# A change to a kernel

A Trainium2 kernel in raw Bass. Each change is traced through the code before it is run; then its result is given, and at the end why.

## The inputs

From the reference program:

~~~python
kernel_name = 'mk_perceiver_d4_seqx_r8_a6d029'
~~~

The reference program's inputs, by name, type and shape:

~~~text
x: float32 [32, 32, 128]
ctx_1024: float32 [32, 257, 128]
fside_Bx16xSxS2_0: float32 [32, 16, 32, 257]
mask_BxS2_bk1: bool [32, 257]
L0_xattn_Wk: float32 [128, 128]
L0_xattn_Wv: float32 [128, 128]
L0_xattn_bv: float32 [128]
L0_xattn_Wq: float32 [128, 128]
L0_xattn_bq: float32 [128]
L0_xattn_Wo: float32 [128, 128]
L0_xattn_bo: float32 [128]
L0_attn_Wq: float32 [128, 128]
L0_attn_Wk: float32 [128, 128]
L0_attn_Wv: float32 [128, 128]
L0_attn_Wg: float32 [128, 128]
L0_attn_Wo: float32 [128, 128]
L0_attn_gamma: float32 [128]
L0_attn_beta: float32 [128]
L0_ffn_Wg: float32 [128, 8]
L0_ffn_Ws1: float32 [128, 256]
L0_ffn_Ws3: float32 [128, 256]
L0_ffn_Ws2: float32 [256, 128]
L0_ffn_We1: float32 [8, 128, 256]
L0_ffn_We3: float32 [8, 128, 256]
L0_ffn_We2: float32 [8, 256, 128]
L1_xattn_Wq: float32 [128, 1024]
L1_xattn_Wkv: float32 [128, 2048]
L1_xattn_Wo: float32 [1024, 128]
L1_xattn_bo: float32 [128]
L1_attn_wq: float32 [128, 128]
L1_attn_wk: float32 [32, 128]
L1_attn_wv: float32 [32, 128]
L1_attn_wo: float32 [128, 128]
L1_ffn_gate_w: float32 [128, 4]
L1_ffn_gate_b: float32 [4]
L1_ffn_dp_w1: float32 [128, 64]
L1_ffn_dp_b1: float32 [64]
L1_ffn_dp_w2: float32 [64, 1]
L1_ffn_dp_b2: float32 [1]
L1_ffn_ew1: float32 [4, 128, 256]
L1_ffn_eb1: float32 [4, 256]
L1_ffn_ew2: float32 [4, 256, 128]
L1_ffn_eb2: float32 [4, 128]
L2_xattn_Wq: float32 [128, 128]
L2_xattn_Wk: float32 [128, 128]
L2_xattn_Wv: float32 [128, 128]
L2_xattn_Wo: float32 [128, 128]
L2_xattn_W1: float32 [512, 128]
L2_xattn_b1: float32 [512]
L2_xattn_W2: float32 [128, 512]
L2_xattn_b2: float32 [128]
L2_xattn_g1: float32 [128]
L2_xattn_be1: float32 [128]
L2_xattn_g2: float32 [128]
L2_xattn_be2: float32 [128]
L2_attn_Wq: float32 [128, 128]
L2_attn_bq: float32 [128]
L2_attn_Wk: float32 [128, 128]
L2_attn_bk: float32 [128]
L2_attn_Wv: float32 [128, 128]
L2_attn_bv: float32 [128]
L2_attn_Wo: float32 [128, 128]
L2_attn_bo: float32 [128]
L2_attn_rel_bias: float32 [32, 16]
L2_attn_W1: float32 [128, 128]
L2_attn_b1: float32 [128]
L2_attn_W2: float32 [128, 128]
L2_attn_b2: float32 [128]
L2_ffn_Wg: float32 [4, 128, 4]
L2_ffn_bg: float32 [4, 4]
L2_ffn_W1: float32 [4, 128, 512]
L2_ffn_b1: float32 [4, 512]
L2_ffn_W2: float32 [4, 512, 128]
L2_ffn_b2: float32 [4, 128]
L3_xattn_Wq: float32 [128, 128]
L3_xattn_bq: float32 [128]
L3_xattn_Wk: float32 [128, 128]
L3_xattn_bk: float32 [128]
L3_xattn_Wv: float32 [128, 128]
L3_xattn_bv: float32 [128]
L3_xattn_Wo: float32 [128, 128]
L3_xattn_bo: float32 [128]
L3_attn_W_qkv: float32 [384, 128]
L3_attn_W_proj: float32 [128, 128]
L3_attn_b_proj: float32 [128]
L3_attn_ln_gamma: float32 [128]
L3_attn_ln_beta: float32 [128]
L3_attn_spatial_centers: float32 [128, 2]
L3_ffn_U1: float32 [128, 32]
L3_ffn_V1: float32 [32, 512]
L3_ffn_b1: float32 [512]
L3_ffn_U2: float32 [512, 32]
L3_ffn_V2: float32 [32, 128]
L3_ffn_b2: float32 [128]
~~~

## The kernel

This version passes the check below. Parts that the changes do not touch are left out, as marked.

~~~python
from contextlib import ExitStack
import concourse.bass as bass
from concourse import mybir
F32 = mybir.dt.float32
I32 = mybir.dt.int32
ALU = mybir.AluOpType
ACT = mybir.ActivationFunctionType
AX = mybir.AxisListType.X
P = 128
B = 32
S = 32
NT = B * S // P
TOK = B * S
KEYS = 257
KPAD = 260
H = 16
HG = 4
DK = 8
# ... lines 19 to 24 left out
def weight_plan():
    groups = {
# ... lines 27 to 39 left out
    at, spans = 0, {}
# ... lines 41 to 47 left out
SPANS, WTOTAL = weight_plan()
# ... lines 49 to 53 left out
COLS = {"l0x_bq": 0, "l0x_bv": 1, "l3x_bq": 2, "l3x_bk": 3, "l2a_b1": 4, "l1f_dpb1": 5, "l3x_bv": 6,
# ... lines 55 to 64 left out
    def up(self, name, k=1):
        self.n[name] = self.n.get(name, 0) + k
        return self.value(name)
# ... lines 68 to 81 left out
def perceiver(nc, ctxT, ctxN, fside, mask, wpack, wrows, l1x_w, units, relb, x_in, out):
    ctx = ExitStack()
    with ctx:
# ... lines 85 to 88 left out
        X = sb("X", [P, NT, P])
        XN = sb("XN", [P, NT, P])
        XNT = sb("XNT", [P, TOK])
        Y = sb("Y", [P, NT, P])
        Z = sb("Z", [P, NT, P])
        ZT = sb("ZT", [P, TOK])
        OT = sb("OT", [P, TOK])
        ACC = sb("ACC", [P, NT, P])
        ACCB = sb("ACCB", [P, NT, P])
# ... lines 98 to 102 left out
        SM = sb("SM", [P, 1456])
        AR = sb("AR", [P, 18432])
        MK = sb("MK", [P, 3, B], I32)
        PS = ctx.enter_context(nc.psum_tensor("PS", [P, 8, 512], F32))
        PSF = PS[:, :, :].rearrange("p b n -> p (b n)")
        def w(name):
            a, n = SPANS[name]
            return W[:, a:a + n]
# ... lines 111 to 121 left out
        ident = w("ident")
# ... lines 123 to 144 left out
        sig = {n: ctx.enter_context(nc.semaphore(n)) for n in names}
# ... lines 146 to 195 left out
        c_q = ar(0, TOK)
        c_un = [ar(512 * half, 512) for half in range(2)]
        c_vc = ar(1024, TOK)
        c_kb = ar(2048, 4096)
# ... lines 200 to 212 left out
        second = SM[:, 728:736]
# ... lines 214 to 224 left out
        flat = lambda a: a[:, :, :].rearrange("p t n -> p (t n)")
# ... lines 226 to 245 left out
        def _(sp):
# ... lines 247 to 350 left out
            for hh, ready in enumerate(("out_a", "out_d")):
                sp.wait_ge(sig[ready], 1)
# ... lines 353 to 355 left out
        def _(pe):
            seen = Tally(pe)
            bank = lambda k: PS[:, k, :]
            def turn(src, ready="norm"):
                for t in range(NT):
# ... lines 361 to 363 left out
                    elif ready and t % 4 == 0:
                        pe.wait_ge(sig[ready], seen.up(ready))
# ... lines 366 to 371 left out
            def x_written(hh, k):
                pe.wait_ge(sig[("x_half_a", "x_half_d")[hh]], k)
            def carry(src):
                for hh in range(2):
                    pe.matmul(bank(6 + hh), ident, flat(src)[:, 512 * hh:512 * hh + 512], start=True, stop=False,
                              skip_group_check=True)
# ... lines 378 to 394 left out
                def up(q, hh, first=False):
                    if hh == 0:
                        pe.wait_ge(sig[f"unit_landed{q}"], seen.up(f"unit_landed{q}", 16))
                    for c in range(2):
                        if not first:
                            pe.wait_ge(sig["h_ready"], seen.up("h_ready"))
                        m = pe.matmul(bank(2 * c), WB[:, q, 128 * c:128 * c + 128],
                                      src[:, 512 * hh:512 * hh + 512], start=True, stop=True)
                        if gated:
                            m = pe.matmul(bank(2 * c + 1), WB[:, q, UNIT + 128 * c:UNIT + 128 * c + 128],
                                          src[:, 512 * hh:512 * hh + 512], start=True, stop=True)
                        m.then_inc(sig["up_ready"], 1)
# ... lines 407 to 457 left out
            pe.transpose(PS[:, 7, 0:32], c_last, ident[0:32, 0:32]).then_inc(sig["last_turned"], 1)
# ... lines 459 to 508 left out
            for t in range(NT):
# ... lines 510 to 513 left out
                m = pe.matmul(bank((t + 4) % 8), XNT[:, P * t:P * t + P], w("l0a_qkvg"), start=True, stop=True)
# ... lines 515 to 517 left out
            for hh in range(2):
                m = pe.matmul(bank(hh), w("blockones"), lk[:, 4 * hh:4 * hh + 4, 128:256], start=True, stop=True)
            m.then_inc(sig["l0a_ksum"], 1)
            def weight_products(m_out):
                for odd in range(2):
                    r = slice(64 * odd, 64 * odd + 64)
# ... lines 524 to 541 left out
            x_written(0, 2)
# ... lines 543 to 548 left out
            ff("l0f", XNT, second=True)
# ... lines 550 to 560 left out
            def y_s(k, first):
# ... lines 562 to 567 left out
                for c in range(2):
                    m = pe.matmul(bank(1 + c), c_T[k][:, P * c:P * c + P], rhs, start=True, stop=True)
                m.then_inc(sig["ys_ready"], 1)
            def y_l(first):
                if not first:
                    pe.wait_ge(sig["yl_clip"], seen.up("yl_clip"))
                for k in range(4):
                    m = pe.matmul(PS[32 * k:32 * k + 32, 3, :], c_lastT,
                                  y_Q[:, k, :, :].rearrange("p h n -> p (h n)"), start=True, stop=True,
                                  skip_group_check=True)
                m.then_inc(sig["yl_mm"], 1)
            def y_lt():
                pe.wait_ge(sig["yl_copied"], seen.up("yl_copied"))
                for g in range(HG):
                    m = pe.transpose(PS[:, 3, P * g:P * g + P], y_S[:, P * g:P * g + P], ident)
                m.then_inc(sig["yl_turned"], 1)
            def y_t(k):
# ... lines 585 to 587 left out
                for g in range(HG):
                    m = pe.transpose(PS[:, 6, P * g:P * g + P], y_U[:, g, :], ident)
                m.then_inc(sig["yt_ready"], 1)
            def y_u(k):
                q = k % 2
                pe.wait_ge(sig["yexp"], seen.up("yexp"))
                for g in range(HG):
# ... lines 595 to 637 left out
            seen.up("yclip")
            seen.up("yl_clip")
            pe.wait_ge(sig["bias_ready"], 2)
            pe.matmul(bank(6), ident, flat(X)[:, 0:512], start=True, stop=False, skip_group_check=True)
            pe.wait_ge(sig["yo_taken"], seen.up("yo_taken"))
            def second_half(hh):
# ... lines 644 to 675 stand in the diff
                    for h in range(4):
                        m = pe.matmul(PS[32 * h:32 * h + 32, 6 + half, 32 * i:32 * i + 32]
                                      .rearrange("p (g d) -> p g d", g=HG),
                                      source(16 * half + i), by_head[:, h], start=True, stop=True,
                                      skip_group_check=True)
                m.then_inc(sig["cv_ready"], 1)
            def c_turn(u, to=None):
                pe.wait_ge(sig["c_exp"], seen.up("c_exp"))
                for tt in range(4):
                    m = pe.transpose(PS[:, u if to is None else to, P * tt:P * tt + P], c_p[u][:, P * tt:P * tt + P],
                                     ident)
                m.then_inc(sig["c_turned"], 1)
            def c_pair_bias(half):
                for i in range(16):
                    tt, b = i // 4, i % 4
                    for g in range(HG):
                        at = P * (16 * half + i) + 32 * g
                        pe.matmul(PS[32 * g:32 * g + 32, 2 + half, 32 * i:32 * i + 32], c_vb[:, at:at + 32],
                                  c_rt[:, P * tt + 32 * b:P * tt + 32 * b + 32], start=True, stop=True,
                                  skip_group_check=True)
            def c_weigh(u):
# ... lines 697 to 700 left out
                for i in range(16):
                    tt, b = i // 4, i % 4
                    for v in (u, u + 1):
                        g = v % 4
                        at = P * (16 * half + i) + 32 * g
                        m = pe.matmul(PS[32 * g:32 * g + 32, 4 * half, 32 * i:32 * i + 32], c_vb[:, at:at + 32],
                                      c_pt[v][:, P * tt + 32 * b:P * tt + 32 * b + 32], start=True, stop=True,
                                      skip_group_check=True)
                if u % 4 == 2:
                    m.then_inc(sig["c_values"], 1)
            def c_turn_sums(half):
                pe.wait_ge(sig["c_rec"], seen.up("c_rec"))
                pe.transpose(PS[0:64, 4 * half + 1, 0:P], c_sum[half], ident).then_inc(sig["c_rec_turned"], 1)
            def c_spread(half):
# ... lines 715 to 717 left out
                for tt in range(4):
                    m = pe.matmul(PS[:, 4 * half + 1, P * tt:P * tt + P], c_select[0:64, P * tt:P * tt + P],
                                  c_recT[half][0:64, :], start=True, stop=True, skip_group_check=True)
                m.then_inc(sig["c_spread"], 1)
            def out_taken(hh):
                pe.wait_ge(sig["c_out"], seen.up("c_out"))
            def fill(hh, src):
                pe.matmul(bank(6 + hh), ident, flat(src)[:, 512 * hh:512 * hh + 512], start=True, stop=False,
                          skip_group_check=True)
            def project_half(hh, weight):
                for t in range(4 * hh, 4 * hh + 4):
                    m = pe.matmul(PS[:, 6 + hh, P * (t % 4):P * (t % 4) + P], OT[:, P * t:P * t + P], weight,
# ... lines 730 to 759 stand in the diff
                c_turn(5)
                c_spread(0)
                c_turn(6, 2)
                if bias:
                    pe.wait_ge(sig["bias_ready"], bias)
                fill(0, X)
# ... lines 766 to 780 stand in the diff
                    m = pe.transpose(PS[:, 0, P * tt:P * tt + P], r_table[:, P * tt:P * tt + P], ident)
                m.then_inc(sig["bias_turned"], 1)
# ... lines 783 to 794 stand in the diff
                c_turn(3)
                c_weigh(0)
                c_turn(4)
                c_weigh(2)
                c_pair_bias(0)
                c_turn_sums(0)
                c_turn(5)
                c_spread(0)
                c_turn(6)
                c_weigh(4)
                c_turn(7)
                c_pair_bias(1)
# ... lines 807 to 813 stand in the diff
            x_written(0, 4)
            for t in range(NT):
                if t % 4 == 0:
                    half_taken(t // 4)
                m = pe.matmul(PS[:, 6, 4 * t:4 * t + 4], XNT[:, P * t:P * t + P], w("l1f_gate"),
# ... lines 819 to 824 left out
            x_written(1, 4)
# ... lines 826 to 829 left out
            ff("l1f", XNT, second=True)
            def cross(kname, vname, biased, src, bias=None):
# ... lines 832 to 852 left out
                def x_turn(q, pair, last=False):
                    if biased or last or pair:
                        pe.wait_ge(sig["xexp"], seen.up("xexp", 2))
                    for c in range(2):
                        for g in (2 * pair, 2 * pair + 1):
                            m = pe.transpose(PS[:, 6 + pair, 256 * c + P * (g % 2):256 * c + P * (g % 2) + P],
                                             x_p[q][:, g, P * c:P * c + P], ident)
                    m.then_inc(sig["xpt_ready"], 1)
                def x_pv(k, first=False, last=False):
# ... lines 862 to 869 left out
                    for g in range(HG):
                        pe.matmul(PS[32 * g:32 * g + 32, 1, 384:448], sel,
                                  x_m[q][:, g, :, :].rearrange("p a f -> p (a f)"), start=True, stop=True,
                                  skip_group_check=True)
                    for c in range(2):
                        for g in range(HG):
                            m = pe.matmul(PS[32 * g:32 * g + 32, 1, 256:384], x_v[k][:, c, 32 * g:32 * g + 32],
                                          x_pt[:, c, P * g:P * g + P], start=(c == 0), stop=(c == 1),
                                          skip_group_check=True)
# ... lines 879 to 897 left out
                if biased:
                    pe.wait_ge(sig["rows_landed"], 16)
                    for k, name in enumerate(("l2x_g1", "l2x_be1")):
                        pe.transpose(PS[:, 7, P + P * k:2 * P + P * k], row(name), ident)
# ... lines 902 to 938 left out
            out_taken(0)
            out_taken(1)
# ... lines 941 to 988 left out
        def _(act):
            seen = Tally(act)
            def f(o, i, fn=ACT.Identity, **k):
                return act.activation(o, i, fn, **k)
            def prepare(fn):
                f(SM[:, 592:593], ident[:, 0:1], fn).then_inc(sig["act_ran"], 1)
                act.wait_ge(sig["act_ran"], seen.up("act_ran"))
# ... lines 996 to 1013 left out
            def turned(dst, then=None, carried=False, **affine):
                act.wait_ge(sig["turned"], seen.up("turned"))
                seen.up("turned")
                f(dst[:, 0:512], PS[:, 0, :], **affine).then_inc(sig["turned_a"], 1)
                act.wait_ge(sig["turned_a"], seen.up("turned_a"))
                if carried:
                    act.copy(flat(X)[:, 0:512], PS[:, 6, :]).then_inc(sig["x_half_a"], 1)
                    act.wait_ge(sig["x_half_a"], seen.up("x_half_a"))
                if then:
                    prepare(then)
# ... lines 1024 to 1072 left out
            f(l0_qp, PSF[:, 2048:3072], scale=float(P) ** -0.5).then_inc(sig["l0s_q_ready"], 1)
# ... lines 1074 to 1093 left out
            for hh in range(2):
                t4 = slice(4 * hh, 4 * hh + 4)
                b4 = slice(4 - 4 * hh, 8 - 4 * hh)
                act.wait_ge(sig["l0a_mm"], seen.up("l0a_mm", 4))
                f(le[:, t4, :], PS[:, b4, 0:256], ACT.Exp).then_inc(sig["act_ran"], 1)
                act.wait_ge(sig["act_ran"], seen.up("act_ran"))
# ... lines 1100 to 1104 left out
            def weight_products(m_out):
                dst, scale = ((y_A, float(DH1) ** -0.5), (y_M, 1.0))[m_out]
                for k in range(4):
                    act.wait_ge(sig["y_w_ready"], seen.up("y_w_ready"))
                    f(dst[:, 4 * k:4 * k + 4, :], PS[:, 2 + k, :].rearrange("p (h n) -> p h n", h=4),
                      scale=scale).then_inc(sig["y_w_taken"], 1)
# ... lines 1111 to 1174 left out
                      {k: 1 for k in ("yo_ready", "yl_mm", "yl_copied", "yl_clip", "yl_exp")}, lambda i: y_chunk())
            y_chunk(last=True)
            y_t(2, False)
            y_t(3, False)
            seen.up("ys_ready", 4)
            seen.up("yu_ready", 2)
            seen.up("yl_ready", 4)
            seen.up("yo_ready")
            def c_keys(half, heads, ready=None):
                if ready:
# ... lines 1185 to 1192 stand in the diff
                act.wait_ge(sig["c_shift"], seen.up("c_shift"))
                f(c_p[u], c_p[u], ACT.Exp).then_inc(sig["c_exp"], 1)
                act.wait_ge(sig["c_exp"], seen.up("c_exp"))
            def c_turned(u, at=None):
                act.wait_ge(sig["c_turned"], seen.up("c_turned"))
                act.copy(c_pt[u], PS[:, u if at is None else at, :]).then_inc(sig["c_pt_taken"], 1)
                act.wait_ge(sig["c_pt_taken"], seen.up("c_pt_taken"))
# ... lines 1200 to 1203 left out
            def c_weighed(half):
                act.wait_ge(sig["c_values"], seen.up("c_values"))
                act.copy(c_un[half], PS[:, 4 * half, :]).then_inc(sig["c_un_taken"], 1)
                act.wait_ge(sig["c_un_taken"], seen.up("c_un_taken"))
            def c_values(half):
                act.wait_ge(sig["cv_ready"], seen.up("cv_ready"))
                act.copy(c_vc[:, 512 * half:512 * half + 512], PS[:, 6 + half, :]).then_inc(sig["cv_taken"], 1)
                act.wait_ge(sig["cv_taken"], seen.up("cv_taken"))
            def self_attention(scale, second_norm=False):
                norm(carried_tile, XN)
                turned(XNT[:, :])
                if second_norm:
                    act.wait_ge(sig["second_var"], 1)
# ... lines 1217 to 1237 stand in the diff
                c_turned(3)
                c_exp(5)
                c_turned(4)
                c_weighed(0)
                c_sums(0)
                c_exp(6)
# ... lines 1244 to 1249 left out
            self_attention(float(DK) ** -0.5)
# ... lines 1251 to 1257 left out
            f(g_z[:, 2, :], g_z[:, 1, :], ACT.Exp, scale=-1.0).then_inc(sig["gate_act"], 1)
# ... lines 1259 to 1265 left out
            def cross(bk):
# ... lines 1267 to 1278 left out
                def x_exp(q, g):
                    if g % 2 == 0:
                        act.wait_ge(sig["xmax"], seen.up("xmax"))
                    src, scale = (PS[:, 2 + g, 0:KEYS], 1.0) if bk else (x_s[q][:, g, :], -1.0)
                    f(x_p[q][:, g, :], src, ACT.Exp, bias=x_neg[q][:, g:g + 1], scale=scale,
                      accum_out=x_sum[q][:, g:g + 1]).then_inc(sig["xexp"], 1)
                    act.wait_ge(sig["xexp"], seen.up("xexp"))
                def x_four(first=False, last=False):
                    for k in range(4):
# ... lines 1288 to 1291 left out
                        for g in range(HG):
# ... lines 1293 to 1304 left out
            turned(ZT[:, :], LAYERS_FF["l2x"][1], scale=z_scale, bias=z_shift)
# ... lines 1306 to 1320 left out
            act.copy(c_rt, PS[:, 0, :]).then_inc(sig["bias_taken_r"], 1)
            act.wait_ge(sig["bias_taken_r"], 1)
            act.wait_ge(sig["pair_landed"], 16 * H)
            dst = c_kb[:, 0:2048].rearrange("p (n h m c) -> p h n m c", n=16, h=4, m=2)
            of = pair_part(1)[:, 0:32, :].rearrange("p (n m) c -> p n m c", m=2)
            for h in (0, 1):
                name = "ck_taken" if h else "act_ran"
                f(dst[:, h], of, scale=w("mask4")[:, h:h + 1]).then_inc(sig[name], 1)
                act.wait_ge(sig[name], seen.up(name))
            act.copy(c_q[:, 512:1024].rearrange("p (m c) -> p m c", c=H), pair_part(0)[:, 32:64, :])                .then_inc(sig["pair_q"], 1)
            act.wait_ge(sig["pair_q"], 1)
            c_values(0)
            c_values(1)
# ... lines 1334 to 1363 left out
            self_attention(float(DK) ** -0.5, True)
# ... lines 1365 to 1373 left out
            act.copy(flat(X)[:, 0:512], PS[:, 6, :]).then_inc(sig["out_a"], 1)
            act.wait_ge(sig["out_a"], 1)
        @block.vector
        def _(dve):
# ... lines 1378 to 1390 left out
            def first_shift():
                dve.wait_ge(sig["std_ready"], seen.up("std_ready"))
                dve.reciprocal(SD[:, 1, 0:4], SD[:, 0, 0:4]).then_inc(sig["dve_ran"], 1)
# ... lines 1394 to 1397 left out
            def second_tiles(src, dst):
                dve.wait_ge(sig["std_ready"], seen.up("std_ready"))
                dve.reciprocal(SD[:, 1, 4:8], SD[:, 0, 4:8]).then_inc(sig["dve_ran"], 1)
# ... lines 1401 to 1418 left out
            def turned(dst, carried=False, g=None, b=None):
                dve.wait_ge(sig["turned"], seen.up("turned", 2))
                if g is None:
                    ins = dve.tensor_copy(dst[:, 512:1024], PS[:, 1, :])
                else:
                    ins = dve.tensor_scalar(dst[:, 512:1024], PS[:, 1, :], g, b, ALU.mult, ALU.add)
                ins.then_inc(sig["turned_d"], 1)
                dve.wait_ge(sig["turned_d"], seen.up("turned_d"))
                if carried:
                    dve.tensor_copy(flat(X)[:, 512:1024], PS[:, 7, :]).then_inc(sig["x_half_d"], 1)
                    dve.wait_ge(sig["x_half_d"], seen.up("x_half_d"))
            def rank_gates(E, low):
                pairs = NT * E * E
# ... lines 1432 to 1448 left out
            def share(E, weights):
# ... lines 1450 to 1453 left out
                dve.tensor_reduce(g_m, rk, AX, ALU.add).then_inc(sig["dve_ran"], 1)
                dve.wait_ge(sig["dve_ran"], seen.up("dve_ran"))
                dve.reciprocal(g_m, g_m).then_inc(sig["dve_ran"], 1)
# ... lines 1457 to 1463 left out
                dve.tensor_reduce(g_m, gl, AX, ALU.max).then_inc(sig["dve_ran"], 1)
# ... lines 1465 to 1467 left out
            def ff(layer, into=ACC, middle=None):
# ... lines 1469 to 1475 left out
                def add(e, hh):
                    dve.wait_ge(sig["down_ready"], seen.up("down_ready"))
                    for t in range(4):
                        y = PS[:, 4 + hh, 128 * t:128 * t + 128]
                        a = into[:, 4 * hh + t, :]
                        if weighed:
                            ins = dve.scalar_tensor_tensor(out=a, in0=y, scalar=f_w[:, 4 * hh + t, bass.ds(e, 1)],
                                                           in1=a, op0=ALU.mult, op1=ALU.add)
                        else:
                            ins = tt(a, y, a, ALU.add)
                        name = "down_used" if t == 3 else "dve_ran"
                        ins.then_inc(sig[name], 1)
# ... lines 1488 to 1537 left out
            def expert_biases(into):
                dve.wait_ge(sig["bias_ready"], seen.up("bias_ready"))
                tt(flat(into), flat(into), flat(ACCB), ALU.add).then_inc(sig["bias_taken"], 1)
# ... lines 1541 to 1563 left out
            def l0_values(s, q):
                dve.wait_ge(sig["l0s_exp"], seen.up("l0s_exp"))
                dve.reciprocal(l0_sum[q], l0_sum[q]).then_inc(sig["dve_ran"], 1)
# ... lines 1567 to 1597 left out
                dve.tensor_scalar(lq[:, t4, :], PS[:, b4, 0:256], 0.0, None, ALU.max).then_inc(sig["dve_ran"], 1)
# ... lines 1599 to 1609 left out
            dve.tensor_reduce(r1, qk.rearrange("p (m d) -> p m d", d=DK), AX, ALU.add).then_inc(sig["dve_ran"], 1)
# ... lines 1611 to 1615 left out
            dve.tensor_reduce(r2, qs.rearrange("p (m d) -> p m d", d=DK), AX, ALU.add).then_inc(sig["dve_ran"], 1)
            dve.wait_ge(sig["dve_ran"], seen.up("dve_ran"))
            dve.tensor_scalar(r2, r2, 1e-6, None, ALU.add).then_inc(sig["dve_ran"], 1)
            dve.wait_ge(sig["dve_ran"], seen.up("dve_ran"))
            dve.reciprocal(r2, r2).then_inc(sig["dve_ran"], 1)
# ... lines 1621 to 1623 left out
            tt(lv.rearrange("p (m d) -> p m d", d=DK), lv.rearrange("p (m d) -> p m d", d=DK),
                   r1.unsqueeze(2).broadcast_to([P, 128, DK]), ALU.mult).then_inc(sig["dve_ran"], 1)
# ... lines 1626 to 1628 left out
            for hh in range(2):
                if hh == 0:
                    dve.wait_ge(sig["norm_act"], 12)
                s = slice(512 * hh, 512 * hh + 512)
                tt(flat(Z)[:, s], flat(Z)[:, s], flat(ACC)[:, s], ALU.mult).then_inc(sig["dve_ran"], 1)
                dve.wait_ge(sig["dve_ran"], seen.up("dve_ran"))
                tt(flat(Z)[:, s], flat(Z)[:, s], flat(ACCB)[:, s], ALU.add).then_inc(sig["stream_ready"], 1)
# ... lines 1636 to 1641 left out
            dve.tensor_copy(g_l, g_e).then_inc(sig["dve_ran"], 1)
            dve.wait_ge(sig["dve_ran"], seen.up("dve_ran"))
            rank_gates(8, w("rank_low8"))
            dve.tensor_scalar(g_rank, g_rank, 2.0, None, ALU.is_lt).then_inc(sig["dve_ran"], 1)
            dve.wait_ge(sig["dve_ran"], seen.up("dve_ran"))
            share(8, g_e)
            dve.tensor_scalar(f_w[:, :, 0:8], f_w[:, :, 0:8], 1.0 / 3.0, None, ALU.mult).then_inc(sig["dve_ran"], 1)
# ... lines 1649 to 1656 left out
            dve.tensor_scalar(y_hi, MK[:, :, :], 10.0, -5.0, ALU.mult, ALU.add).then_inc(sig["dve_ran"], 1)
            dve.wait_ge(sig["dve_ran"], seen.up("dve_ran"))
            def y_clip(b, first):
# ... lines 1660 to 1662 left out
                for c in range(2):
                    ins = dve.tensor_scalar(y_C[:, c, :], PS[:, 1 + c, :], -5.0, y_hi[:, c, bass.ds(b, 1)],
                                            ALU.max, ALU.min)
                    name = "yclip" if c else "dve_ran"
                    ins.then_inc(sig[name], 1)
                    seen.up(name)
                dve.wait_ge(sig["yclip"], seen.up("yclip", 0))
            def y_last_clip(c):
                dve.wait_ge(sig["yl_turned"], seen.up("yl_turned"))
                own = PS[:, 3, :].rearrange("p (g m) -> p g m", g=HG)
# ... lines 1673 to 1678 left out
            def y_norm(k, first):
# ... lines 1680 to 1685 left out
                dve.reciprocal(y_r, t[:, :, P]).then_inc(sig["dve_ran"], 1)
# ... lines 1687 to 1689 left out
                tt(y_U, t[:, :, 0:P], y_r.unsqueeze(2).broadcast_to([P, HG, P]), ALU.mult).then_inc(sig["yu_taken"], 1)
# ... lines 1691 to 1713 left out
            def c_shift(u):
                dve.wait_ge(sig["c_scores"], seen.up("c_scores"))
                src = PSF[:, 512 * u:512 * u + 512].rearrange("p (m k) -> p m k", k=32)
                dve.tensor_reduce(c_max[u], src, AX, ALU.max).then_inc(sig["dve_ran"], 1)
# ... lines 1718 to 1721 left out
            def c_sums(u):
# ... lines 1723 to 1727 left out
                if u % 4 == 3:
                    dve.reciprocal(by, by).then_inc(sig["c_rec"], 1)
                    dve.wait_ge(sig["c_rec"], seen.up("c_rec"))
            def c_close(half, pairs):
                dve.wait_ge(sig["c_un_taken"], seen.up("c_un_taken"))
                dve.wait_ge(sig["c_spread"], seen.up("c_spread"))
                dst = c_un[half] if pairs else OT[:, 512 * half:512 * half + 512]
                tt(dst, PS[:, 4 * half + 1, :], c_un[half], ALU.mult)\
                    .then_inc(sig["dve_ran" if pairs else "c_out"], 1)
                if not pairs:
                    dve.wait_ge(sig["c_out"], seen.up("c_out"))
                    return
                dve.wait_ge(sig["dve_ran"], seen.up("dve_ran"))
                tt(OT[:, :].rearrange("p (c x) -> p x c", c=H)[:, 32 * half:32 * half + 32, :],
# ... lines 1742 to 1754 stand in the diff
                        c_sums(u - 1)
                c_close(0, pairs)
# ... lines 1757 to 1763 stand in the diff
            dve.wait_ge(sig["gate_mm"], seen.up("gate_mm", 2))
            ps = PS[:, 7, 0:NT]
            small = row("small")
            z = lambda j: g_z[:, j, :]
            dve.tensor_scalar(z(0), ps, small[:, SMALL_DPB2:SMALL_DPB2 + 1], None, ALU.add)\
                .then_inc(sig["dve_ran"], 1)
            dve.wait_ge(sig["dve_ran"], seen.up("dve_ran"))
            dve.tensor_scalar(z(1), z(0), -1.0, None, ALU.mult).then_inc(sig["dve_ran"], 1)
# ... lines 1772 to 1774 left out
            dve.tensor_scalar(z(0), z(0), 0.0, None, ALU.max).then_inc(sig["dve_ran"], 1)
# ... lines 1776 to 1779 left out
            dve.tensor_scalar(z(0), z(0), 0.5, 1.0 / 1.5, ALU.subtract, ALU.mult).then_inc(sig["dve_ran"], 1)
            dve.wait_ge(sig["dve_ran"], seen.up("dve_ran"))
            dve.tensor_scalar(z(0), z(0), 0.0, 1.0, ALU.max, ALU.min).then_inc(sig["dve_ran"], 1)
            dve.wait_ge(sig["dve_ran"], seen.up("dve_ran"))
            dve.tensor_scalar(z(0), z(0), 3.0, 1.0, ALU.mult, ALU.add).then_inc(sig["dve_ran"], 1)
            dve.wait_ge(sig["dve_ran"], seen.up("dve_ran"))
            dve.tensor_scalar(z(1), z(0), 1.5, 1.0, ALU.is_ge, ALU.add).then_inc(sig["dve_ran"], 1)
            dve.wait_ge(sig["dve_ran"], seen.up("dve_ran"))
            dve.tensor_scalar(z(4), z(0), 2.5, None, ALU.is_gt).then_inc(sig["dve_ran"], 1)
# ... lines 1789 to 1791 left out
            dve.tensor_scalar(z(4), z(0), 3.5, None, ALU.is_ge).then_inc(sig["dve_ran"], 1)
# ... lines 1793 to 1808 left out
            def take_queries(bq):
                dve.wait_ge(sig["xq_mm"], seen.up("xq_mm"))
                scale = float(DK) ** -0.5
                if bq:
                    ins = dve.tensor_scalar(x_q, PSF[:, 1024:2048], col(bq), scale, ALU.add, ALU.mult)
                else:
                    ins = dve.tensor_scalar(x_q, PSF[:, 1024:2048], scale, None, ALU.mult)
                ins.then_inc(sig["xq_ready"], 1)
                dve.wait_ge(sig["xq_ready"], seen.up("xq_ready"))
            def cross(biased, bv):
                dve.wait_ge(sig["vlast_ready"], seen.up("vlast_ready"))
                if biased:
                    dve.tensor_copy(z_scale, PS[:, 7, P:P + 1]).then_inc(sig["dve_ran"], 1)
                    dve.tensor_copy(z_shift, PS[:, 7, 2 * P:2 * P + 1]).then_inc(sig["dve_ran"], 1)
# ... lines 1823 to 1825 left out
                def x_max(k, pair):
                    q = k % 2
                    dve.wait_ge(sig["xs_ready"], seen.up("xs_ready"))
                    if biased:
# ... lines 1830 to 1832 left out
                        for g in (2 * pair, 2 * pair + 1):
                            ins = dve.tensor_tensor_reduce(
                                out=x_s[q][:, g, :], in0=PS[:, 2 + g, 0:KEYS], in1=c_F[k][:, g, :], scale=-1.0,
                                scalar=3.0e38, op0=ALU.add, op1=ALU.min, accum_out=x_neg[q][:, g:g + 1])
                            name = "xmax" if g % 2 else "dve_ran"
                            ins.then_inc(sig[name], 1)
# ... lines 1839 to 1855 left out
                def x_tail(b, q, first=False):
# ... lines 1857 to 1859 left out
                    m4 = w("mask4").unsqueeze(2).broadcast_to([P, 4, 32])
                    tt(x_t[q][:, 0:4, :], PS[:, 1, 256:384].rearrange("p (h q) -> p h q", h=4), m4, ALU.mult)\
                        .then_inc(sig["xt_ready"], 1)
                    dve.reciprocal(x_rec[q], PS[:, 1, 384:416]).then_inc(sig["xt_ready"], 1)
# ... lines 1864 to 1903 left out
            tt(flat(ACC), PSF[:, 3072:4096], flat_rows("l2x_b2"), ALU.add).then_inc(sig["acc_ready"], 1)
# ... lines 1905 to 1909 left out
            tt(flat(X)[:, 0:512], flat(X)[:, 0:512], flat(Z)[:, 0:512], ALU.add).then_inc(sig["dve_ran"], 1)
# ... lines 1911 to 1915 left out
            tt(flat(X)[:, 512:1024], flat(X)[:, 512:1024], flat(Z)[:, 512:1024], ALU.add).then_inc(sig["dve_ran"], 1)
# ... lines 1917 to 1927 left out
            dst = c_kb[:, 0:2048].rearrange("p (n h m c) -> p h n m c", n=16, h=4, m=2)
            of = pair_part(1)[:, 0:32, :].rearrange("p (n m) c -> p n m c", m=2)
            dve.tensor_copy(c_q[:, 0:512].rearrange("p (m c) -> p m c", c=H), pair_part(0)[:, 0:32, :])                .then_inc(sig["dve_ran"], 1)
            seen.up("dve_ran")
            for h in (2, 3):
                name = "ck_taken_d" if h == 3 else "dve_ran"
                dve.tensor_scalar(dst[:, h], of, w("mask4")[:, h:h + 1], None, ALU.mult)\
                    .then_inc(sig[name], 1)
                dve.wait_ge(sig[name], seen.up(name))
            attend(True)
# ... lines 1938 to 1947 left out
            for hh in range(2):
                s = slice(512 * hh, 512 * hh + 512)
                if hh == 0:
                    dve.wait_ge(sig["norm_act"], 4 * 13)
                tt(flat(X)[:, s], flat(X)[:, s], flat(Y)[:, s], ALU.add).then_inc(sig["dve_ran"], 1)
# ... lines 1953 to 1960 left out
            dve.tensor_copy(flat(ACC), flat(XN)).then_inc(sig["dve_ran"], 1)
# ... lines 1962 to 1972 left out
                dve.tensor_scalar(g_rank[:, 0:32], g_rank[:, 0:32], 2.0, None, ALU.is_lt).then_inc(sig["dve_ran"], 1)
# ... lines 1974 to 1982 left out
            dve.wait_ge(sig["w_l3"], 16)
            take_queries("l3x_bq")
            cross(False, "l3x_bv")
            layernorm(carried_tile, XN, True)
            tt(second, MV[:, :, 1], SD[:, 1, :], ALU.mult).then_inc(sig["dve_ran"], 1)
# ... lines 1988 to 1998 stand in the diff
            dve.tensor_copy(f_pt[:, 512:1024], PS[:, 3, :]).then_inc(sig["lin_taken_d"], 1)
            dve.wait_ge(sig["lin_taken_d"], seen.up("lin_taken_d"))
            dve.memset(flat(ACC), 0.0).then_inc(sig["dve_ran"], 1)
            dve.wait_ge(sig["dve_ran"], seen.up("dve_ran"))
            ff("l3f")
            turned(ZT[:, :])
            dve.wait_ge(sig["proj_ready"], seen.up("proj_ready", 2))
            dve.tensor_copy(flat(X)[:, 512:1024], PS[:, 7, :]).then_inc(sig["out_d"], 1)
            dve.wait_ge(sig["out_d"], 1)
        @block.gpsimd
        def _(pool):
# ... lines 2010 to 2024 left out
            ready = sig["rows_landed"]
# ... lines 2026 to 2033 left out
            def stage(s, q):
                if not (isinstance(s, int) and s < 2):
                    pool.wait_ge(sig["l0s_scores"], seen.up("l0s_scores"))
                pool.wait_ge(ready, 16)
# ... lines 2038 to 2044 left out
            for dst, name in ((ACC, "l0a_gamma"), (ACCB, "l0a_beta")):
                pool.tensor_tensor(dst[:, :, :], ar(5120, 1024).rearrange("p (t n) -> p t n", t=NT), rows_t(name),
# ... lines 2047 to 2049 left out
            def pair_bias_table():
                pool.wait_ge(sig["relb_landed"], 64)
                pool.wait_ge(sig["w_l2"], 16)
                for j in range(4):
                    r = slice(32 * j, 32 * j + 32)
# ... lines 2055 to 2075 left out
            def y_last_values(k, first):
# ... lines 2077 to 2081 left out
                pool.tensor_tensor(y_T[k % 2], y_last[k].unsqueeze(1).broadcast_to([P, HG, FQ]),
                                   y_pl[:, :, k].unsqueeze(2).broadcast_to([P, HG, FQ]), ALU.mult)\
# ... lines 2084 to 2092 left out
            def spread_values():
                for tt in range(4):
                    pool.tensor_copy(c_select[0:64, P * tt:P * tt + P].rearrange("p (g h d) -> p g h d", g=HG, h=4),
                                     ident[0:64, 0:64].rearrange("p (g t h) -> p g t h", g=HG, t=4)[:, :, tt]
                                     .unsqueeze(3).broadcast_to([64, HG, 4, DK]))                        .then_inc(sig["c_select" if tt == 3 else "pool_ran"], 1)
                    seen.up("c_select" if tt == 3 else "pool_ran")
                each = w("head_mask")[:, 0:32].rearrange("p (h d) -> p h d", h=4).unsqueeze(1).broadcast_to([P, 64, 4, DK])
                for half in range(2):
                    pool.wait_ge(sig["cv_taken"], seen.up("cv_taken"))
                    of = c_vc[:, 512 * half:512 * half + 512].rearrange("p (m d) -> p m d", d=DK)
                    pool.tensor_tensor(c_vb[:, 2048 * half:2048 * half + 2048].rearrange("p (m h d) -> p m h d", h=4, d=DK),
                                       of.unsqueeze(2).broadcast_to([P, 64, 4, DK]), each, ALU.mult)\
# ... lines 2105 to 2107 left out
            def expert_bias(names):
                pool.wait_ge(sig["expert_weights"], seen.up("expert_weights"))
                for e, name in enumerate(names):
                    we = f_w[:, :, e:e + 1].broadcast_to([P, NT, P])
                    dst = ACCB if e == 0 else Z
                    pool.tensor_tensor(dst[:, :, :], rows_t(name), we, ALU.mult).then_inc(sig["pool_ran"], 1)
                    pool.wait_ge(sig["pool_ran"], seen.up("pool_ran"))
                    if e:
                        ins = pool.tensor_tensor(ACCB[:, :, :], ACCB[:, :, :], Z[:, :, :], ALU.add)
                        name = "bias_ready" if e == 3 else "pool_ran"
                        ins.then_inc(sig[name], 1)
# ... lines 2119 to 2121 left out
            def spread(extra):
# ... lines 2123 to 2132 left out
                def x_sums(q, a):
                    if a == 0:
                        pool.wait_ge(sig["xexp"], seen.up("xexp", HG))
# ... lines 2136 to 2189 left out
            of = pair_part(1)[:, 32:64, :].rearrange("p (n m) c -> p n m c", m=2)
            for h in range(4):
                pool.tensor_scalar(keys[:, :, h], of, w("mask4")[:, h:h + 1], None, ALU.mult)\
                    .then_inc(sig["ck_taken_p" if h == 3 else "pool_ran"], 1)
                if h < 3:
                    seen.up("pool_ran")
            pool.wait_ge(sig["ck_taken_p"], 1)
# ... lines 2197 to 2213 left out
            pool.wait_ge(sig["second_root"], 1)
# ... lines 2215 to 2224 left out
            pool.wait_ge(sig["x_half_d"], 5)
# ... lines 2226 to 2228 left out
            pool.wait_ge(sig["x_half_d"], 6)
            bias("l3f_b2")
    return nc
def kernel(**inputs):
# ... lines 2233 to 2239 left out
    def put(name, m):
        at, n = SPANS[name]
# ... lines 2242 to 2286 left out
    def put_col(name, v):
        at = SPANS["cols"][0] + COLS[name]
# ... lines 2289 to 2376 left out
~~~

## The check

Each version is built for the chip and then run in the instruction-level simulator with its race detector on. The run must end, and the outputs must be finite and agree with the reference within bounds. A version can fail by a data race, a semaphore race, a deadlock, NaN or inf, wrong values, a read of memory that it has not written, or a refusal by the build. The simulator fills memory that was never written with NaN and refuses most reads of bytes that still belong to an earlier tile.

## Change 1, to the kernel above

~~~diff
--- before.py
+++ after.py
@@ -644,32 +644,28 @@
                 if hh:
                     pe.matmul(bank(7), ident, flat(X)[:, 512:1024], start=True, stop=False, skip_group_check=True)
             project(OT, ident, second_half)
-            def c_scores(half, query, causal):
-                out = lambda b, g: PS[32 * b:32 * b + 32, 4 * half + g, :]
-                def hide(g):
+            def taken(*names):
+                for name in names:
+                    pe.wait_ge(sig[name], seen.up(name))
+            def c_out_at(half, b, g):
+                return PS[32 * b:32 * b + 32, 4 * half + g, :]
+            def c_hide(half, groups):
+                for g in groups:
                     r = slice(32 * g, 32 * g + 32)
                     for b in range(4):
-                        pe.matmul(out(b, g).rearrange("p (m k) -> p m k", k=32), ident[r, r],
+                        pe.matmul(c_out_at(half, b, g).rearrange("p (m k) -> p m k", k=32), ident[r, r],
                                   w("causal")[r].unsqueeze(1).broadcast_to([32, 16, 32]), start=True, stop=False,
                                   skip_group_check=True)
-                if causal and half == 0:
-                    for g in range(HG):
-                        hide(g)
-                for name in ("ck_taken", "cq_taken", "cq_taken_d"):
-                    if half in kq_waits[name]:
-                        pe.wait_ge(sig[name], seen.up(name))
-                for g in range(HG):
-                    r = slice(32 * g, 32 * g + 32)
-                    if half and g >= 2:
-                        pe.wait_ge(sig["cv_taken"], seen.up("cv_taken"))
-                    if causal and half:
-                        hide(g)
-                    for tt in range(4):
-                        for b in range(4):
+            def c_scores(half, groups, query, causal=False):
+                for tt in range(4):
+                    for b in range(4):
+                        for g in groups:
+                            r = slice(32 * g, 32 * g + 32)
                             n = 16 * half + 4 * tt + b
-                            m = pe.matmul(out(b, g)[:, P * tt:P * tt + P], query(n)[r], c_kb[r, P * n:P * n + P],
-                                          start=not causal, stop=True, skip_group_check=True)
-                    m.then_inc(sig["c_scores"], 1)
+                            m = pe.matmul(c_out_at(half, b, g)[:, P * tt:P * tt + P], query(n)[r],
+                                          c_kb[r, P * n:P * n + P], start=not causal, stop=True,
+                                          skip_group_check=True)
+                m.then_inc(sig["c_scores"], len(groups))
             def c_values(half, source, weight):
                 by_head = weight.rearrange("p (g h d) -> p h g d", g=HG, h=4)
                 for i in range(16):
@@ -730,30 +726,40 @@
                                   start=False, stop=True, skip_group_check=True)
                 m.then_inc(sig["proj_ready"], 1)
             def self_attention(q, k, v, o, wrote, causal, bias=None):
-                kq_waits.update(ck_taken=(0, 1), cq_taken=(1,), cq_taken_d=(0,))
                 query = lambda n: c_q[:, 32 * n:32 * n + 32]
                 token = lambda n: XNT[:, 32 * n:32 * n + 32]
                 def one(k, hh, name, weight):
                     pe.matmul(bank(k), weight, XNT[:, 512 * hh:512 * hh + 512], start=True, stop=True)\
                         .then_inc(sig[name], 1)
+                first, second = (0, 1), (2, 3)
+                hide = c_hide if causal else lambda half, groups: None
                 turn(XN)
                 half_taken(0)
-                one(4, 0, "ck_ready", w(k))
-                one(5, 0, "cq_ready", w(q))
+                one(2, 0, "ck_ready", w(k))
+                one(3, 0, "cq_ready", w(q))
                 half_taken(1)
-                c_scores(0, query, causal)
+                hide(0, first)
                 one(4, 1, "ck_ready", w(k))
+                taken("ck_taken", "ck_taken_d", "cq_taken_d")
+                c_scores(0, first, query, causal)
+                x_written(0, wrote)
+                c_values(0, token, w(v))
+                hide(0, second)
+                c_scores(0, second, query, causal)
+                x_written(1, wrote)
+                c_values(1, token, w(v))
                 one(5, 1, "cq_ready", w(q))
                 c_turn(0)
-                x_written(0, wrote)
-                c_values(0, token, w(v))
+                taken("ck_taken", "cq_taken")
+                hide(1, first)
+                c_scores(1, first, query, causal)
                 c_turn(1)
-                x_written(1, wrote)
-                c_values(1, token, w(v))
-                c_scores(1, query, causal)
+                taken("cv_taken", "cv_taken")
+                hide(1, second)
+                c_scores(1, second, query, causal)
                 c_turn(2)
+                c_turn(3)
                 c_weigh(0)
-                c_turn(3)
                 c_turn(4)
                 c_weigh(2)
                 c_turn_sums(0)
@@ -766,15 +772,14 @@
                 c_weigh(4)
                 c_turn(7, 3)
                 fill(1, X)
-                out_taken(0)
-                project_half(0, w(o))
                 c_turn_sums(1)
                 c_weigh(6)
                 c_spread(1)
+                out_taken(0)
+                project_half(0, w(o))
                 out_taken(1)
                 project_half(1, w(o))
             def pair_attention():
-                kq_waits.update(ck_taken=(0,), cq_taken=(), cq_taken_d=())
                 query = lambda n: c_q[:, 32 * n:32 * n + 32]
                 value = lambda n: c_v[:, 32 * n:32 * n + 32]
                 for tt in range(4):
@@ -783,12 +788,13 @@
                 for half in range(2):
                     pe.wait_ge(sig["pair_v"], half + 1)
                     c_values(half, value, ident)
-                pe.wait_ge(sig["ck_taken_d"], 1)
-                pe.wait_ge(sig["bias_taken_r"], 1)
-                c_scores(0, query, False)
-                pe.wait_ge(sig["ck_taken_p"], 1)
-                pe.wait_ge(sig["pair_q"], 1)
-                c_scores(1, query, False)
+                taken("ck_taken", "ck_taken_d", "bias_taken_r")
+                c_scores(0, (0, 1), query)
+                c_scores(0, (2, 3), query)
+                taken("ck_taken_p", "pair_q")
+                c_scores(1, (0, 1), query)
+                taken("cv_taken", "cv_taken")
+                c_scores(1, (2, 3), query)
                 c_turn(0)
                 c_turn(1)
                 c_turn(2)
@@ -807,7 +813,6 @@
                 c_turn_sums(1)
                 c_weigh(6)
                 c_spread(1)
-            kq_waits = {}
             pe.wait_ge(sig["w_l1"], 16)
             self_attention("l1a_q", "l1a_k", "l1a_v", "l1a_o", 3, True)
             turn(XN)
@@ -1185,8 +1190,9 @@
                     act.wait_ge(sig[ready], seen.up(ready))
                 dst = c_kb[:, 2048 * half:2048 * half + 2048].rearrange("p (n h k) -> p h n k", n=16, h=4)
                 for h in heads:
-                    ins = f(dst[:, h], PS[:, 4, :].rearrange("p (n k) -> p n k", n=16), scale=w("mask4")[:, h:h + 1])
-                    name = "ck_taken" if h == 3 else "act_ran"
+                    ins = f(dst[:, h], PS[:, 2 + 2 * half, :].rearrange("p (n k) -> p n k", n=16),
+                            scale=w("mask4")[:, h:h + 1])
+                    name = "ck_taken" if h == (1, 3)[half] else "act_ran"
                     ins.then_inc(sig[name], 1)
                     act.wait_ge(sig[name], seen.up(name))
             def c_exp(u):
@@ -1217,21 +1223,21 @@
                     f(second, second, ACT.Sqrt, bias=eps_col).then_inc(sig["second_std"], 1)
                     act.wait_ge(sig["second_std"], 1)
                 prepare(ACT.Exp)
-                c_keys(0, range(4), "ck_ready")
+                c_keys(0, (0, 1), "ck_ready")
                 act.copy(flat(X)[:, 0:512], PS[:, 6, :]).then_inc(sig["x_half_a"], 1)
                 act.wait_ge(sig["x_half_a"], seen.up("x_half_a"))
+                c_keys(1, (0, 1), "ck_ready")
+                c_values(0)
                 c_exp(0)
-                c_keys(1, (0, 1), "ck_ready")
+                c_keys(1, (2, 3))
                 c_exp(1)
-                c_keys(1, (2, 3))
+                c_values(1)
                 act.wait_ge(sig["cq_ready"], seen.up("cq_ready", 2))
                 f(c_q[:, 512:1024], PS[:, 5, :], scale=scale).then_inc(sig["cq_taken"], 1)
                 act.wait_ge(sig["cq_taken"], seen.up("cq_taken"))
                 c_turned(0)
-                c_values(0)
                 c_exp(2)
                 c_turned(1)
-                c_values(1)
                 c_exp(3)
                 c_turned(2)
                 c_exp(4)
@@ -1742,13 +1748,25 @@
                    PS[:, 2 + half, :].rearrange("p (x c) -> p x c", c=H), c_un[half].rearrange("p (x c) -> p x c", c=H),
                    ALU.add).then_inc(sig["c_out"], 1)
                 dve.wait_ge(sig["c_out"], seen.up("c_out"))
-            def attend(pairs=False):
+            def attend(pairs=False, then=None):
                 if not pairs:
+                    dve.wait_ge(sig["ck_ready"], seen.up("ck_ready"))
+                    seen.up("ck_ready")
+                    dst = c_kb[:, 0:2048].rearrange("p (n h k) -> p h n k", n=16, h=4)
+                    for h in (2, 3):
+                        name = "ck_taken_d" if h == 3 else "dve_ran"
+                        dve.tensor_scalar(dst[:, h], PS[:, 2, :].rearrange("p (n k) -> p n k", n=16),
+                                          w("mask4")[:, h:h + 1], None, ALU.mult).then_inc(sig[name], 1)
+                        dve.wait_ge(sig[name], seen.up(name))
                     dve.wait_ge(sig["cq_ready"], seen.up("cq_ready"))
                     seen.up("cq_ready")
-                    dve.tensor_scalar(c_q[:, 0:512], PS[:, 5, :], float(DK) ** -0.5, None, ALU.mult)\
+                    dve.tensor_scalar(c_q[:, 0:512], PS[:, 3, :], float(DK) ** -0.5, None, ALU.mult)\
                         .then_inc(sig["cq_taken_d"], 1)
                     dve.wait_ge(sig["cq_taken_d"], seen.up("cq_taken_d"))
+                    dve.tensor_copy(flat(X)[:, 512:1024], PS[:, 7, :]).then_inc(sig["x_half_d"], 1)
+                    dve.wait_ge(sig["x_half_d"], seen.up("x_half_d"))
+                    if then:
+                        then()
                 for u in range(8):
                     c_shift(u)
                     if u:
@@ -1757,7 +1775,7 @@
                 c_sums(7)
                 c_close(1, pairs)
             layernorm(carried_tile, XN, True)
-            turned(XNT[:, :], True)
+            turned(XNT[:, :])
             attend()
             layernorm(carried_tile, XN, True)
             turned(XNT[:, :], True)
@@ -1988,11 +2006,12 @@
             dve.wait_ge(sig["dve_ran"], seen.up("dve_ran"))
             tt(second, second, SD[:, 1, :], ALU.mult).then_inc(sig["second_var"], 1)
             dve.wait_ge(sig["second_var"], 1)
-            turned(XNT[:, :], True)
-            dve.wait_ge(sig["second_std"], 1)
-            dve.reciprocal(second, second).then_inc(sig["second_root"], 1)
-            dve.wait_ge(sig["second_root"], 1)
-            attend()
+            turned(XNT[:, :])
+            def second_root():
+                dve.wait_ge(sig["second_std"], 1)
+                dve.reciprocal(second, second).then_inc(sig["second_root"], 1)
+                dve.wait_ge(sig["second_root"], 1)
+            attend(then=second_root)
             layernorm(carried_tile, XN, True)
             turned(XNT[:, :], True)
             dve.wait_ge(sig["lin_ready"], 3 + 3 + 2 + 2)
~~~

### Trace

1. The diff, hunk by hunk.
- Hunk 644 (PE): adds `taken`, `c_out_at`, `c_hide`; `c_scores` takes `groups`, loops g innermost, increments `c_scores` once by `len(groups)`. Banks `4 * half + g`.
- Hunk 730 (PE `self_attention`): half-0 keys go to bank 2, queries to bank 3; half-1 keys stay in bank 4, queries in bank 5; scores, values and turns are reordered.
- Hunk 766: `out_taken(0)` and `project_half(0, ...)` move behind `c_spread(1)`.
- Hunk 783 (`pair_attention`): waits through `taken`, scores in pairs of groups.
- Hunk 807: `kq_waits` is removed.
- Hunk 1185 (ACT `c_keys`): reads bank `2 + 2 * half`; `ck_taken` at h == 1 for half 0, h == 3 for half 1.
- Hunk 1217 (ACT order): half-0 keys for heads (0, 1) only; `c_values` moves earlier.
- Hunk 1742 (DVE `attend`): heads (2, 3) of half-0 keys from bank 2, `ck_taken_d`; queries from bank 3; the bank 7 copy with `x_half_d` moves here; hook `then`.
- Hunks 1757 and 1988 (DVE): `turned` without the carried copy; `second_root` becomes the hook.

2. Bank 2 has two readers. PE writes it with `one(2, 0, "ck_ready", w(k))`, so `ck_ready` becomes 1. ACT runs `c_keys(0, (0, 1), "ck_ready")`: it waits for `ck_ready` >= 1 and reads `PS[:, 2 + 2 * half, :]`, which is bank 2, all 128 partitions, for h = 0 and then h = 1. DVE in `attend` waits `dve.wait_ge(sig["ck_ready"], seen.up("ck_ready"))`, also value 1, and reads `PS[:, 2, :]` for h = 2 and h = 3. Does anything order the two readers? Before its reads DVE waits on `turned`, `turned_d` and `ck_ready`. `turned_d` and `dve_ran` are its own semaphores. ACT before and between its reads waits on `turned_a`, `second_var`, `second_std`, `act_ran`, `ck_ready` and `ck_taken`. `second_var` comes from DVE before `turned(XNT[:, :])`, so it precedes both sets of reads and separates nothing. `ck_taken` and `ck_taken_d` meet only at PE, in `taken("ck_taken", "ck_taken_d", "cq_taken_d")`, after both readers finish. Both engines are released by one increment. The Trainium skill, page "PSUM — Partial Sum Buffer", states that two engines on the same bank and quadrant at once raise a collision, ScalarE read against VectorE read included, and that colliding readers mostly get wrong data. These two reads are unordered on every schedule, in the first `self_attention` call.

3. The neighbouring split in `pair_attention` is of a different kind. There ACT handles h in (0, 1) and DVE h in (2, 3) from `pair_part(1)`, a source that GpSimd also reads. GpSimd cannot touch PSUM, so that source is not a bank, and it lends no support to the split in step 2.

4. Writes to `c_kb[:, 0:2048]`. ACT writes `dst[:, 0]` and `dst[:, 1]`, DVE writes `dst[:, 2]` and `dst[:, 3]`, under `"p (n h k) -> p h n k"`. Within each 128-column block n, ACT fills columns 0 to 63 and DVE 64 to 127. All four heads are written before PE passes its `taken` line. DVE with one PSUM input and an SBUF pointer scalar is legal.

5. Bank 3. PE writes queries, `cq_ready` = 1; DVE alone reads `PS[:, 3, :]` and raises `cq_taken_d`. `hide(0, second)` overwrites banks 2 and 3 after `taken("ck_taken", "ck_taken_d", "cq_taken_d")`, which closes the reuse. `hide(0, first)` writes banks 0 and 1 after `half_taken(0)` and `half_taken(1)`; the body of `half_taken` is left out.

6. Banks 4 and 5. `one(4, 1, ...)` gives `ck_ready` = 2; ACT reads bank 4 in `c_keys(1, (0, 1))` and `c_keys(1, (2, 3))`, raising `ck_taken` to 2 at h = 3. `one(5, 1, ...)` gives `cq_ready` = 2; ACT waits for `seen.up("cq_ready", 2)` and raises `cq_taken`. `taken("ck_taken", "cq_taken")` stands before `hide(1, first)` overwrites both. Is a cycle possible? ACT reaches `cq_taken` through `c_values(0)`, `c_exp(0)`, `c_exp(1)`, `c_values(1)`. These need `cv_ready` 1 and 2, raised by PE work issued before `c_turn(0)`, and shifts 0 and 1, which DVE makes from scores that PE issued before `c_turn(0)`. PE's `c_values` need `x_half_a` and `x_half_d`, which ACT and DVE raise right after their key and query copies. No wait points backwards.

7. Banks 6 and 7. `c_values(0, ...)` follows `x_written(0, wrote)`, `c_values(1, ...)` follows `x_written(1, wrote)`. The DVE copy of bank 7 moved from `turned` into `attend`, still once per call, so `x_half_d` keeps its count of 3 at the first call. `taken("cv_taken", "cv_taken")` issues two waits, the second for both copies, before `hide(1, second)` writes banks 6 and 7.

8. Semaphore counts. `c_scores` rises by 2 four times per attention: 2, 4, 6, 8. DVE `c_shift(u)` waits for 1 to 8; u = 0 and 1 pass at 2, u = 4 at 6, u = 7 at 8, each after its bank is complete, since the increment sits on the last matmul and matmuls complete in program order. `ck_taken_d`: 1 after the first self-attention; PE and DVE both use `seen.up`, so the pair stage waits for 2 and the last call for 3. `bias_taken_r`, `ck_taken_p` and `pair_q` are taken once, value 1, as before.

9. The new loop order in `c_scores`. For tt = 0, b = 0: g = 0 uses rows 0 to 31 and writes bank 0, g = 1 uses rows 32 to 63 and writes bank 1. Different row tiles go to different banks. Between calls, (0, 1) and (2, 3) again use distinct banks. With `start=not causal` each matmul is a whole group; with `causal`, the hide matmul writes all 512 columns of the quadrant first and sets the bits, so the scores accumulate onto the mask.

10. `c_turn(3)` before `c_weigh(0)`. It waits for the fourth `c_exp`. ACT runs `c_exp(3)` after `c_turned(1)`, which needs only `c_turn(1)`. Bank 3 was read by `c_shift(3)`, which precedes that exp. The waits inside `c_weigh` are left out.

11. `out_taken(0)` moved later. `c_close(0, pairs)` needs `c_un_taken` and `c_spread(0)`, both earlier. `fill(0, X)` and `project_half(0, ...)` keep bank 6 as one group; `c_turn_sums(1)`, `c_weigh(6)` and `c_spread(1)` write banks 5, 4 and 5, leaving its bits alone.

12. `second_root` runs after the bank 7 copy and waits `second_std`, which ACT raises before `prepare(ACT.Exp)`; the value is reachable.

13. Weighing. Counts balance, no cycle appears, and bank reuse by PE is guarded in steps 5 to 7. One fault stands: ACT and DVE read bank 2 on all four quadrants, released by the same `ck_ready` increment, with no semaphore between them. It is met in the first `self_attention`, before any output depends on it. The forecast is a PSUM bank conflict reported as a race; a pass remains possible only if the detector lets two reading engines share a bank.

Verdict before the run: it fails with a data race (chance of passing: 22 in 100).

### Result

The version failed with a data race.

~~~text
PsumBankConflict: PSUM bank conflict (core 0): Activation READ(PS) and the earlier DVE READ(PS) both use PSUM bank 2, partitions 0-31, and nothing orders them: the earlier instruction is DVE instruction #529 and engine Activation is only synchronized with DVE instructions through #527.
Prior Instruction I-8402 : DVE TensorScalarPtr wait:S[ck_ready]>=1 out=[dt.float32@AR_set+2112:[[18432, 128], [128, 16], [1, 32]]] in=[dt.float32@PS_set+1024:[[4096, 128], [1, 512]], dt.float32@W_set+1562:[[6081, 128], [1, 1]]] op0=AluOpType.mult reverse0=False op1=AluOpType.bypass reverse1=False apply_transpose=False is_tensor_scalar_addr=False is_scalar_tensor_tensor=False is_tensor_tensor_scan=False negate_second_output=False  update:S[dve_ran]++1
Current Instruction I-5917 : ACT Activation wait:S[ck_ready]>=1 out=[dt.float32@AR_set+2048:[[18432, 128], [128, 16], [1, 32]]] in=[dt.float32@PS_set+1024:[[4096, 128], [1, 512]], 0, dt.float32@W_set+1560:[[6081, 128], [1, 1]], 0] func=ActivationFunctionType.Identity  update:S[act_ran]++1
~~~

## Trying a fix

Step 2 found this. The message pairs DVE #529, the h = 2 read with `ck_ready` >= 1, against the Activation h = 0 read; Activation knows DVE only through #527. A repair can order the two bank 2 readers, and `ck_taken` already marks the end of ACT's pair.

~~~diff
--- before.py
+++ after.py
@@ -1750,5 +1750,8 @@
                 dve.wait_ge(sig["c_out"], seen.up("c_out"))
             def attend(pairs=False, then=None):
+                seen.up("ck_taken")
                 if not pairs:
+                    dve.wait_ge(sig["ck_taken"], seen.up("ck_taken", 0))
+                    seen.up("ck_taken")
                     dve.wait_ge(sig["ck_ready"], seen.up("ck_ready"))
                     seen.up("ck_ready")
~~~

DVE now starts on bank 2 only after ACT's h = 1 read has finished. ACT raises `ck_taken` to 1 and 2, then 3 in the pair stage, then 4 and 5, so the DVE waits are 1 and 4. ACT waits for each increment before the next, so later ones cannot race the wait. ACT reaches the increment without needing DVE's keys, so no cycle appears. What remains is a fault hidden behind the first, likely in left-out reuse of AR or PSUM. Chance of passing: 80 in 100.

The patched version passed the check.

The run confirms that ordering the two bank 2 readers is enough for the check; the patched version was not run on a chip. The patch cures the fault and keeps the split by heads, but gives up the overlap of the two pairs of key copies. The DVE query copy from bank 3 stands behind the same wait, though it could go first. The `ck_taken` counts of the forecast rest on left-out lines for the number of calls.

## Why change 1 failed

The rule comes from the Trainium skill, page "PSUM — Partial Sum Buffer": two engines may not use one bank and quadrant at once, reads against reads included. Before the change ACT read all four heads of the half-0 keys from bank 4 and DVE read the half-0 queries from bank 5, so these two reads used different banks.

A run on a chip could go wrong too: that page reports a collision error and wrong read data when such reads overlap, likely here with one releasing increment (not run).

The trace in hindsight. Step 2 decided it, with the right cause. Two details there are false. The first is: ACT "before and between its reads waits on ... `ck_taken`"; that wait follows h = 1, the last read of bank 2. The second is that ACT waits on `second_var` and `second_std` only under `second_norm`, so not in the first call, which is `self_attention(float(DK) ** -0.5)`. The finding is unaffected. The result settles the doubt of step 13: the detector refuses two engines' unordered reads of one bank in the same quadrant. "In the first `self_attention` call" fits the message too: each call raises `ck_ready` by 2, so the next call would wait for 3. Steps 5, 7, 8, 10 and 11 rested on left-out lines: `half_taken`, earlier `x_half_d` increments, the number of `pair_attention` calls, the `c_shift` increment and the `half` of `c_weigh`. The trace named no second fault, and the patched version met none in the check.

To carry over. When the evacuation of a matmul result is split between ScalarE and VectorE, check that the two read different PSUM banks or quadrants, or that one waits for the other. A shared "ready" semaphore orders both behind the matmul, not against each other.
